# A change to a kernel

A Trainium2 kernel in raw Bass for eight cores. Each change is traced through the code before it is run; then its result is given, and at the end why.

## The inputs

From the reference program:

~~~python
kernel_name = 'mk_seq_preln_d1_jaxref_2048_523892'
def setup_inputs(seed: int = 0):
    np.random.seed(seed)
    _w = jnp.asarray
    def _L0_attn_setup():
        import jax, jax.numpy as jnp
        import numpy as np
        DIM = 2048
        N_HEAD = 16
        HEAD_DIM = DIM // N_HEAD
        key = jax.random.key(seed)
        k1, k2, k3 = jax.random.split(key, 3)
        B, N = (8, 4096)
        x = jax.random.normal(k1, (B, N, DIM), dtype=jnp.float32)
        w_qkv = jax.random.normal(k2, (3 * DIM, DIM), dtype=jnp.float32) * DIM ** (-0.5)
        w_proj = jax.random.normal(k3, (DIM, DIM), dtype=jnp.float32) * DIM ** (-0.5)
        return {'x': x, 'w_qkv': w_qkv, 'w_proj': w_proj}
    _L0_attn_in = _L0_attn_setup()
    def _L0_ffn_setup():
        import jax, jax.numpy as jnp
        import numpy as np
        LHS_BITS = 8
        RHS_BITS = 8
        def fake_quant(x, bits, axes):
            qmax = 2.0 ** (bits - 1) - 1.0
            amax = jnp.max(jnp.abs(x), axis=axes, keepdims=True)
            scale = jnp.where(amax > 0, amax / qmax, jnp.ones_like(amax))
            q = jnp.clip(jnp.round(x / scale), -qmax, qmax) * scale
            return x + jax.lax.stop_gradient(q - x)
        key = jax.random.key(seed)
        k1, k2, k3 = jax.random.split(key, 3)
        B, S, D, F = (4, 2048, 2048, 2048)
        x = jax.random.normal(k1, (B, S, D), dtype=jnp.float32)
        kernel = jax.random.normal(k2, (D, F), dtype=jnp.float32) * (1.0 / np.sqrt(D))
        bias = jax.random.normal(k3, (F,), dtype=jnp.float32) * 0.02
        return {'x': x, 'kernel': kernel, 'bias': bias}
    _L0_ffn_in = _L0_ffn_setup()
    _d = {
        "L0_attn_x": _L0_attn_in["x"],
        "L0_attn_w_qkv": _L0_attn_in["w_qkv"],
        "L0_attn_w_proj": _L0_attn_in["w_proj"],
        "L0_ffn_kernel": _L0_ffn_in["kernel"],
        "L0_ffn_bias": _L0_ffn_in["bias"],
    }
    _x0 = _d["L0_attn_x"]
    _d["L0_attn_x"] = jax.random.normal(jax.random.fold_in(jax.random.key(seed), 1), (1, 8192, 2048), dtype=_x0.dtype)
    del _x0
    return _d
~~~

## The kernel

This version passes the check below. Parts that the changes do not touch are left out, as marked.

~~~python
import numpy as np
import ml_dtypes
import concourse.bass as bass
import concourse.mybir as mybir
from concourse.bass_utils import run_bass_kernel_spmd
# ... lines 6 to 12 stand in the diff
NL, D, H, HD, E = 1024, 2048, 16, 128, 6144
NT, NC, NE, NG = 8, 16, 48, 32
SCALE = float(HD) ** -0.5
EPS = 1e-5
# ... lines 17 to 33 stand in the diff
NS = Y0 + 32
YORD = ([(k, u) for u in range(4) for k in range(2)]
        + [(k, u) for k in range(2, NT) for u in range(4)])
YIDX = {ku: y for y, ku in enumerate(YORD)}
# ... lines 38 to 102 stand in the diff
    xqT = A("xqT", [128, 16384], BF16, offset=32768)
    yI = A("yI", [128, 16384], I16, offset=32768)
    xr = A("xr", [128, 16384], F32, offset=65536)
    kq = [A(f"kq{u}", [128, 8192], BF16,
            offset=16384 if u == 0 else 131072 + 16384 * (u - 1))
# ... lines 108 to 117 stand in the diff
    C_BN2 = [48, 72]
    C_MV = [96 + 2 * t for t in range(8)]
    C_RS = [112 + t for t in range(8)]
    C_NB = [120 + t for t in range(8)]
# ... lines 122 to 126 left out
    C_NMU = [212 + t for t in range(8)]
# ... lines 128 to 130 left out
    C_RR = [244 + t for t in range(8)]
# ... lines 132 to 134 left out
    C_RY = [276 + t for t in range(8)]
# ... lines 136 to 142 stand in the diff
            sems[name] = nc.semaphore(name).__enter__()
            cnt[name] = 0
        return sems[name]
    def inc(instr, name, k=1):
        h = S_(name)
        instr.then_inc(h, k)
        cnt[name] += k
        return (name, cnt[name])
    def wt(eng, handle):
        eng.wait_ge(S_(handle[0]), handle[1])
# ... lines 153 to 167 left out
    def qkv_dst(e, h):
        T = (qT, kT, vT)[e // 16]
        return T.rearrange("p (x i t) -> p i x t", x=512, i=16, t=2)[
            :, e % 16, 256 * h:256 * h + 256, :]
# ... lines 172 to 177 left out
    def piece_dst(t, i):
        n0 = 128 * (t % 4) + 32 * i
        return aT.rearrange("p (h c n) -> p h c n", h=2, c=NC)[:, 1, :, n0:n0 + 32]
    def piece_cols(t):
# ... lines 182 to 187 stand in the diff
        else:
            eng.wait_ge(S_("qEvS"), j // 2 + 1)
    with nc.Block() as blk:
        @blk.sync
        def _(sync):
            for t in range(NT):
                inc(sync.dma_start(xbuf[t][:, :],
                                   d_xatt[128 * t:128 * (t + 1), :]),
                    f"xL{t}", 16)
# ... lines 197 to 229 stand in the diff
                    V8[b % 2].rearrange("p (c n) -> p c n", c=NC),
                    vT[:, 2048 * b:2048 * (b + 1)]), f"vT{b}", 16)
            def l_transpose(b):
                sync.wait_ge(S_("lQ"), 2 * b + 2)
# ... lines 234 to 248 stand in the diff
                    sync.wait_ge(S_("yRg"), 1)
                inc(sync.dma_start(
                    d_out[128 * k:128 * (k + 1), :].rearrange(
# ... lines 252 to 258 stand in the diff
            l_transpose(1)
            v_transpose(7)
            l_transpose(2)
            sync.wait_ge(S_("tO"), NG)
# ... lines 263 to 272 stand in the diff
            out_store(1)
# ... lines 274 to 285 left out
            sync.wait_ge(S_("oS"), 16 * (NT + 4))
# ... lines 287 to 295 stand in the diff
                                     2048 * i:2048 * (i + 1)]),
                    f"wpL{u}", 16)
# ... lines 298 to 306 left out
            def rstd4(t):
                g.wait_ge(S_("aVar"), t + 1)
                _, m2, rs, nb = piece_cols(t)
                h = inc(g.tensor_tensor(rs, m2[:, :, 1],
                                        cc(C_NHALF).broadcast_to([128, 4]),
# ... lines 312 to 346 stand in the diff
            h = inc(g.tensor_scalar(tt[k % 3][:, 1024:2048], y_int(k)[:, 1024:2048],
                                    cc(C_SY[k]), None, ALU.mult), "gS")
# ... lines 349 to 351 left out
        def _(s):
            def norm(t):
                s.wait_ge(S_("aRs"), 2 * t + 2)
                inc(s.activation(abuf[t % 4][:, :], xbuf[t][:, :], AF.Identity,
                                 bias=cc(C_NB[t]), scale=cc(C_RS[t])), "aN")
            def norm4(t):
                s.wait_ge(S_("aRs4"), 2 * (t - VT) + 2)
                s.wait_ge(S_("aT"), 2 * (t - 3))
                _, _, rs, nb = piece_cols(t)
                for i in range(4):
                    cs = slice(512 * i, 512 * (i + 1))
                    inc(s.activation(abuf[t % 4][:, cs], xbuf[t][:, cs], AF.Identity,
                                     bias=nb[:, i:i + 1], scale=rs[:, i:i + 1]), "aN4")
            def at_evac(t):
                s.wait_ge(S_("aT"), 2 * t + 2)
                src = pH[1][:, :].rearrange("p (c n) -> p c n", c=8)
                inc(s.copy(at_dst(t, 1), src), "aEvS")
# ... lines 369 to 388 stand in the diff
                    s.wait_ge(S_("vTr"), g - 1)
                for j in range(4):
                    cs = slice(128 * j, 128 * (j + 1))
# ... lines 392 to 394 left out
                inc(i, "sEx")
# ... lines 396 to 402 stand in the diff
                           neg[:, :].unsqueeze(1).broadcast_to([128, 4, 128])), "sMk")
# ... lines 404 to 412 left out
            def l_center(b, h):
                cs = slice(1024 * h, 1024 * (h + 1))
# ... lines 415 to 448 left out
            q_evac(2)
# ... lines 450 to 463 stand in the diff
                b, r = (sl - L0) // LP, (sl - L0) % LP
                if 0 <= b < NT:
# ... lines 466 to 485 left out
            s.wait_ge(S_("yS"), NT)
# ... lines 487 to 491 left out
        def _(v):
# ... lines 493 to 507 left out
            def norm(t):
                v.wait_ge(S_("aRs"), t + 5)
                v.wait_ge(S_("aT"), 2 * (t - 3))
# ... lines 511 to 547 left out
            def at_evac(t, both=False):
                v.wait_ge(S_("aT"), 2 * t + 1)
                src = pH[0][:, :].rearrange("p (c n) -> p c n", c=8)
                inc(v.tensor_copy(at_dst(t, 0), src), "aEvV")
                if both:
                    v.wait_ge(S_("aT"), 2 * t + 2)
                    src = pH[1][:, :].rearrange("p (c n) -> p c n", c=8)
                    inc(v.tensor_copy(at_dst(t, 1), src), "aEvS")
# ... lines 556 to 563 stand in the diff
                else:
                    inc(v.tensor_copy(qkv_dst(e, h), qkv_src(j)), "qEvV")
# ... lines 566 to 570 left out
            def bias_quant():
                v.wait_ge(S_("bL"), 16)
                h = inc(v.reduce_max(cc(C_KA), bia[:, :], AX.X,
                                     apply_absolute_value=True), "vS")
                wt(v, h)
                h = scale_of(cc(C_KA), cc(C_KS), cc(C_KR), "vS")
                wt(v, h)
                h = inc(v.tensor_scalar(bia[:, :], bia[:, :],
                                        cc(C_KR), MAGIC, ALU.mult, ALU.add),
                        "vS")
# ... lines 581 to 591 stand in the diff
                h = inc(v.tensor_reduce(
                    kSm[:, 0:4], kMT.rearrange("p (j n) -> p j n", j=4), AX.X,
                    ALU.max), "vS")
                wt(v, h)
                for q in range(1, 4):
                    h = inc(v.tensor_copy(kSm[0:32, 4 * q:4 * q + 4],
                                          kSm[32 * q:32 * q + 32, 0:4]), "vS")
                wt(v, h)
                h = inc(v.tensor_reduce(
                    kSm[0:32, 16:20],
                    kSm[0:32, 0:16].rearrange("p (q j) -> p j q", q=4), AX.X,
                    ALU.max), "vS")
                wt(v, h)
                h = inc(v.tensor_scalar(kSm[0:32, 20:24], kSm[0:32, 16:20], Q,
                                        GUARD, ALU.mult, ALU.max), "vS")
                wt(v, h)
                h = inc(v.reciprocal(kSm[0:32, 24:28], kSm[0:32, 20:24]), "vS")
                wt(v, h)
                for q in range(1, 4):
                    h = inc(v.tensor_copy(kSm[32 * q:32 * q + 32, 20:28],
                                          kSm[0:32, 20:28]), "vS")
                wt(v, h)
                h = inc(v.tensor_copy(
                    kE.rearrange("p (j n) -> p j n", j=8),
# ... lines 616 to 636 stand in the diff
                    cc(C_NM[g % 2], 4),
                    pF[3 + g % 2].rearrange("p (j n) -> p j n", j=4), AX.X,
                    ALU.max, negate=True), "vMx")
            def a_recip(g):
# ... lines 641 to 643 left out
                inc(v.reciprocal(cc(C_RD[g % 2], 4), cc(C_DEN[g % 2], 4)),
                    "vRc")
            def a_transp(g):
                v.wait_ge(S_("gNm"), g + 1)
                if g >= 2:
                    v.wait_ge(S_("tO"), g - 1)
                inc(v.transpose(aTT[g % 2][:, :], Ebuf[g % 2][:, :]), "vTr")
            def p_evac(b, u):
                v.wait_ge(S_("pMM"), 4 * b + u + 1)
# ... lines 653 to 680 left out
            def l_quant(b, h):
                cs = slice(1024 * h, 1024 * (h + 1))
# ... lines 683 to 687 left out
            def y_evac(k, u):
                y = YIDX[(k, u)]
                v.wait_ge(S_("yMM"), y + 1)
# ... lines 691 to 703 stand in the diff
                scale_of(cc(C_YM[k % 2]), cc(C_SY[k]), cc(C_RY[k]), "yS")
# ... lines 705 to 734 left out
# ... lines 735 to 752 stand in the diff
# ... lines 753 to 762 left out
# ... lines 763 to 770 stand in the diff
                            h_y0 = inc(v.reduce_max(
                                cc(C_YM[k % 2] + 1), tt[k % 3][:, 0:1024], AX.X),
# ... lines 773 to 796 left out
            for h2, (f0, f1) in enumerate(LASTF):
                if h2 == 2:
# ... lines 799 to 802 left out
                    h_y4 = inc(v.tensor_scalar(cc(C_YM[k % 2]), cc(C_YM[k % 2]), Q,
                                               GUARD, ALU.mult, ALU.max), "vS")
                v.wait_ge(S_("yMM"), 4 * NT + h2)
# ... lines 806 to 812 stand in the diff
# ... lines 813 to 830 left out
        def _(tn):
            def a_transpose(t):
                tn.wait_ge(S_("aN"), t + 1)
                for hb in range(2):
# ... lines 835 to 841 left out
                    inc(tr, "aT")
            def q_part(j, c0, c1):
# ... lines 844 to 855 stand in the diff
                if c1 == NC:
# ... lines 857 to 863 stand in the diff
# ... lines 864 to 867 left out
# ... lines 868 to 885 stand in the diff
                    c0 = 512 * g + 128 * j
                    mm = tn.matmul(out, qT[:, c0:c0 + 128], kT[:, c0:c0 + 128],
                                   start=False, stop=True, skip_group_check=True)
                inc(mm, "tS")
            def av(g):
# ... lines 891 to 895 left out
                for j in range(4):
                    cs = slice(128 * j, 128 * (j + 1))
# ... lines 898 to 902 left out
            def p_part(b, u, c0, c1):
                f = P0 + 4 * b + u
                if c0 == 0:
# ... lines 906 to 909 left out
                    if f - 3 < P0:
                        wait_job_evac(tn, NQ + f - 3)
# ... lines 912 to 923 left out
            def y_part(k, u, c0, c1):
                y = YIDX[(k, u)]
                if c0 == 0:
                    if u == 0:
                        tn.wait_ge(S_(f"lT{k}"), 16)
                    if k == 0:
                        tn.wait_ge(S_(f"kqL{u}"), 16)
# ... lines 931 to 936 left out
                    if y >= 4:
                        tn.wait_ge(S_("yEv"), y - 3)
# ... lines 939 to 947 left out
            def y_last():
                k, u = NT - 1, 3
                w = kq[u].rearrange("p (f c n) -> p c f n", f=4, c=NC, n=128)
                for h, (f0, f1) in enumerate(LASTF):
                    if h == 0:
                        tn.wait_ge(S_("yEv"), 4 * NT - 4)
# ... lines 954 to 997 left out
# ... lines 998 to 1004 stand in the diff
# ... lines 1005 to 1021 left out
def _host_inputs(L0_attn_x, L0_attn_w_qkv, L0_attn_w_proj, L0_ffn_kernel,
# ... lines 1023 to 1029 left out
    Wk = np.asarray(L0_ffn_kernel, dtype=np.float32).reshape(NC, 128, NC, 128)
# ... lines 1031 to 1037 stand in the diff
    neg = m.astype(BF)
# ... lines 1039 to 1073 left out
~~~

## The check

Each version is built for the chip and then run in the instruction-level simulator with its race detector on. The run must end, and the outputs must be finite and agree with the reference within bounds. A version can fail by a data race, a semaphore race, a deadlock, NaN or inf, wrong values, a read of memory that it has not written, or a refusal by the build. The simulator fills memory that was never written with NaN and refuses most reads of bytes that still belong to an earlier tile.

## Change 1, to the kernel above

~~~diff
--- before.py
+++ after.py
@@ -6,7 +6,9 @@
 BF = ml_dtypes.bfloat16
 F32 = mybir.dt.float32
 BF16 = mybir.dt.bfloat16
+F16 = mybir.dt.float16
 I16 = mybir.dt.int16
+I8 = mybir.dt.int8
 AF = mybir.ActivationFunctionType
 ALU = mybir.AluOpType
 AX = mybir.AxisListType
@@ -17,17 +19,17 @@
 GUARD = 1e-30
 Q = 1.0 / 127.0
 MAGIC = 12582912.0
-NW = 6
-HEADE = 4
-TAILE = NW
-PREP0, PREPN = 8, 4
+NW, NX = 6, 4
+HEADE, SE0, NP = 4, 6, 18
+TAILE = NE - SE0 - 2 * NP
 VT = 6
 JOBS = ([(e, 0) for e in range(HEADE)] + [(e, 1) for e in range(HEADE)]
-        + [(e, h) for e in range(HEADE, NE - TAILE) for h in range(2)]
+        + [(e, h) for e in range(HEADE, SE0) for h in range(2)]
         + [(e, 0) for e in range(NE - TAILE, NE)]
         + [(e, 1) for e in range(NE - TAILE, NE)])
 NJ = len(JOBS)
 JIDX = {jb: j for j, jb in enumerate(JOBS)}
+NH = 2 * SE0
 NQ = NJ - TAILE
 P0 = TAILE
 Y0 = P0 + 32
@@ -38,65 +40,90 @@
 L0, LP = P0 + 5, 6
 LASTF = ((0, 2), (2, 3), (3, 4))
 LASTC = ((1536, 1792), (1792, 2048), (0, 512), (512, 1024), (1024, 1536))
-WP_WITH = {20: (0, 0), 23: (0, 1), 26: (1, 0), 29: (1, 1), 41: (0, 2), 42: (0, 3),
-           43: (1, 2), 44: (1, 3), 45: (2, 0), 46: (2, 1), 47: (2, 2)}
 SLOTB = (0, 1, 5)
 def _qbank(j):
-    if j == 10:
-        return 5
     if j >= NQ:
         return SLOTB[(j - NQ) % 3]
-    return j % 5 if j < NQ - 10 else j % 3
+    if j >= NH:
+        return (j - NH) % 3
+    return {10: 5, 11: 3}.get(j, j % 5)
 QBANK = [_qbank(j) for j in range(NJ)]
 QPREV = [max([i for i in range(j) if QBANK[i] == QBANK[j]], default=None)
          for j in range(NJ)]
+def wslot(e):
+    if e < NW:
+        return e
+    if e < NW + NX:
+        return e
+    return (e - NW - NX) % NW
+def wcount(e):
+    return 16 * (1 + sum(wslot(i) == wslot(e) for i in range(e)))
+def prod(p, m):
+    if p == 0 and m in (2, 5):
+        return 1 if m == 2 else 2
+    if m in (2, 5):
+        return 7 * p - 5 + (4 if m == 2 else 5)
+    o = {1: 1, 4: 2, 3: 3, 7: 6, 6: 7}[m]
+    if p == NP - 1 and m in (7, 6):
+        o -= 2
+    return 2 + 7 * p + o
+def panel_steps(p):
+    return (0, 1) if p < 2 else (1 + (p % 3 == 0) + (p % 6 == 1), 1)
 def build_program():
-    nc = bass.Bass("TRN2", target_bir_lowering=False)
+    nc = bass.Bass("TRN2", target_bir_lowering=False,
+                   dynamic_dma_scratch_size=8192)
     d_xatt = nc.dram_tensor("x_att", [NL, D], F32, kind="ExternalInput").ap()
     d_xres = nc.dram_tensor("x_res", [NL, D], F32, kind="ExternalInput").ap()
     d_wqkv = nc.dram_tensor("wqkv", [128 * NE, D], F32, kind="ExternalInput").ap()
     d_wp = nc.dram_tensor("wp", [512, 8192], F32, kind="ExternalInput").ap()
     d_wk = nc.dram_tensor("wk", [D, D], F32, kind="ExternalInput").ap()
     d_bias = nc.dram_tensor("bias", [1, D], F32, kind="ExternalInput").ap()
-    d_ident = nc.dram_tensor("ident", [128, 128], BF16, kind="ExternalInput").ap()
+    d_ident = nc.dram_tensor("ident", [128, 128], F16, kind="ExternalInput").ap()
     d_neg = nc.dram_tensor("neg", [128, 128], BF16, kind="ExternalInput").ap()
     d_out = nc.dram_tensor("out", [NL, D], F32, kind="ExternalOutput").ap()
-    d_kq = nc.dram_tensor("kq_spill", [512, 8192], BF16).ap()
+    d_kq = nc.dram_tensor("kq_spill", [512, 8192], I8).ap()
+    d_ks = nc.dram_tensor("ks_spill", [1, D], F32).ap()
     d_bq = nc.dram_tensor("bq_spill", [1, D], F32).ap()
-    BASE = 16640
+    BASE = 8448
     def A(name, shape, dt, offset):
         return nc.alloc_sbuf_tensor_at(name, shape, dt, offset=BASE + offset)
-    aT = A("aT", [128, 16384], BF16, offset=0)
+    aT = A("aT", [128, 16384], F16, offset=0)
     qT = A("qT", [128, 16384], BF16, offset=32768)
     kT = A("kT", [128, 16384], BF16, offset=65536)
     vT = A("vT", [128, 16384], BF16, offset=98304)
     wpq = [A(f"wpq{u}", [128, 8192], BF16,
-             offset=131072 + 16384 * u) for u in range(4)]
-    wqb = [A(f"wqb{i}", [128, 2048], BF16, offset=180224 + 4096 * i)
-           for i in range(NW)]
+             offset=131072 + 16384 * u if u < 3 else 188416) for u in range(4)]
+    wqb = [A(f"wqb{i}", [128, 2048], BF16,
+             offset=180224 + 4096 * i if i < NW else 98304 + 4096 * (i - NW))
+           for i in range(NW + NX)]
+    sA = {m: A(f"sA{m}", [128, 4096], F16, offset=o)
+          for m, o in ((1, 131072), (6, 139264), (7, 147456))}
+    wS = {m: A(f"wS{m}", [128, 1024], BF16, offset=o)
+          for m, o in ((2, 155648), (5, 157696), (6, 159744), (7, 161792),
+                       (1, 208896))}
+    part = [A(f"part{i}", [128, 512], F32, offset=216800 + 2048 * i)
+            for i in range(2)]
     Ebuf = [A(f"Ebuf{i}", [128, 512], BF16, offset=204800 + 1024 * i)
             for i in range(2)]
     aTT = [A(f"aTT{i}", [128, 512], BF16, offset=206848 + 1024 * i)
            for i in range(2)]
-    ident = A("ident", [128, 128], BF16, offset=210944)
+    ident = A("ident", [128, 128], F16, offset=210944)
     neg = A("neg", [128, 128], BF16, offset=211200)
     cols = A("cols", [128, 312], F32, offset=211456)
     xbuf = [A(f"xbuf{t}", [128, 2048], F32,
               offset=(131072 + 8192 * t) if t < 6 else (65536 + 8192 * (t - 6)))
             for t in range(NT)]
-    abuf = [A(f"abuf{i}", [128, 2048], BF16, offset=81920 + 4096 * i)
+    abuf = [A(f"abuf{i}", [128, 2048], F16, offset=81920 + 4096 * i)
             for i in range(4)]
     wkf = [A(f"wkf{i}", [128, 2048], F32, offset=163840 + 8192 * i)
            for i in range(2)]
-    kqr = [A(f"kqr{i}", [128, 2048], BF16, offset=155648 + 4096 * i)
+    kqr = [A(f"kqr{i}", [128, 2048], I8, offset=212704 + 2048 * i)
            for i in range(2)]
-    wkz = A("wkz", [128, 2048], F32, offset=139264)
     bia = A("bia", [128, 2048], F32, offset=65536)
     kM = A("kM", [128, 128], F32, offset=204800)
     kMT = A("kMT", [128, 128], F32, offset=205312)
     kE = A("kE", [128, 256], F32, offset=205824)
-    kRow = [A(f"kRow{i}", [128, 256], F32, offset=206848 + 2048 * i)
-            for i in range(2)]
+    kRow = A("kRow", [128, 256], F32, offset=206848)
     kSm = A("kSm", [128, 32], F32, offset=207872)
     hst = A("hst", [128, 256], F32, offset=204800)
     sT = qT
@@ -108,10 +135,11 @@
           for u in range(4)]
     V8 = [A(f"V8{i}", [128, 2048], BF16, offset=4096 * i) for i in range(2)]
     zb = A("zb", [128, 2048], F32, offset=8192)
-    qx = A("qx", [128, 2048], BF16, offset=196608)
+    qx = A("qx", [128, 2048], BF16, offset=180224)
     bqb = A("bqb", [128, 2048], F32, offset=0)
-    tt = [A(f"tt{i}", [128, 2048], F32,
-            offset=180224 + 8192 * i if i < 2 else 200704) for i in range(3)]
+    ksb = A("ksb", [128, 2048], F32, offset=212704)
+    tt = [A(f"tt{i}", [128, 2048], F32, offset=184320 + 8192 * i)
+          for i in range(3)]
     def cc(i, n=1):
         return cols[:, i:i + n]
     C_BN = [0, 24]
@@ -136,7 +164,7 @@
     C_EPS = 284
     C_NHALF = 285
     pF = [nc.alloc_psum_tensor(f"pF{i}", [128, 512], F32) for i in range(6)]
-    pH = [nc.alloc_psum_tensor(f"pH{i}", [128, 1024], BF16) for i in range(2)]
+    pH = [nc.alloc_psum_tensor(f"pH{i}", [128, 1024], F16) for i in range(2)]
     sems, cnt = {}, {}
     def S_(name):
         if name not in sems:
@@ -182,6 +210,19 @@
         c0 = 96 + 32 * (t - VT)
         m2 = hst[:, c0:c0 + 8].rearrange("p (i k) -> p i k", i=4)
         return c0, m2, hst[:, c0 + 8:c0 + 12], hst[:, c0 + 12:c0 + 16]
+    def pair_cols(p):
+        return SE0 + 2 * p, SE0 + 2 * p + 1
+    def pair_scale(p):
+        return SCALE if SE0 + 2 * p < 16 else 1.0
+    def bank_src(i):
+        return pF[i][:, :].rearrange("p (x t) -> p x t", x=256, t=2)
+    def part_src(p):
+        return part[p % 2].rearrange("p (x t) -> p x t", x=256, t=2)
+    def w_half(p, i, h):
+        return wqb[wslot(pair_cols(p)[i])][:, 1024 * h:1024 * (h + 1)]
+    def wait_pair_loaded(eng, p):
+        for e in pair_cols(p):
+            eng.wait_ge(S_(f"wL{wslot(e)}"), wcount(e))
     def wait_job_evac(eng, j):
         if j % 2 == 0:
             eng.wait_ge(S_("qEvV"), j // 2 + 1)
@@ -197,33 +238,38 @@
                 if t == 0:
                     inc(sync.dma_start(ident[:, :], d_ident[:, :]), "cL", 16)
             inc(sync.dma_start(neg[:, :], d_neg[:, :]), "cN", 16)
-            sync.wait_ge(S_("qMM"), 4)
+            sync.wait_ge(S_("qMM"), 8)
             inc(sync.dma_start(wkf[0][:, :], d_wk[0:128, :]), "kL0", 16)
             inc(sync.dma_start(wkf[1][:, :], d_wk[128:256, :]), "kL1", 16)
-            sync.wait_ge(S_("qMM"), 5)
             inc(sync.dma_start(bia[:, :], d_bias.partition_broadcast(128)),
                 "bL", 16)
-            sync.wait_ge(S_("bQ"), 1)
-            inc(sync.dma_start(d_bq[:, :], bia[0:1, :]), "bSt", 16)
             for ft in range(NC):
-                sync.wait_ge(S_("kZ"), ft + 1)
+                if ft == 1:
+                    sync.wait_ge(S_("bQ"), 1)
+                    inc(sync.dma_start(d_bq[:, :], bia[0:1, :]), "bSt", 16)
+                sync.wait_ge(S_("kQ"), ft + 1)
                 if ft + 2 < NC:
                     inc(sync.dma_start(
                         wkf[ft % 2][:, :],
                         d_wk[128 * (ft + 2):128 * (ft + 3), :]),
                         f"kL{ft % 2}", 16)
                 u, f4 = ft // 4, ft % 4
-                sync.wait_ge(S_("kQ"), ft + 1)
                 inc(sync.dma_start(
                     d_kq[128 * u:128 * (u + 1), 2048 * f4:2048 * (f4 + 1)],
                     kqr[ft % 2][:, :]), f"kSp{ft % 2}", 16)
+                inc(sync.dma_start(d_ks[:, 128 * ft:128 * (ft + 1)],
+                                   kRow[0:1, 0:128]), "kRs", 16)
             def v_transpose(b):
                 if b == 0:
                     sync.wait_ge(S_("qEvV"), NQ // 2)
                     sync.wait_ge(S_("qEvS"), NQ // 2)
+                    sync.wait_ge(S_("sC11"), NP)
+                    sync.wait_ge(S_("sC21"), NP)
                 elif b == 4:
                     sync.wait_ge(S_("qEvV"), NJ // 2)
                     sync.wait_ge(S_("qEvS"), NJ // 2)
+                    sync.wait_ge(S_("sC12"), NP)
+                    sync.wait_ge(S_("sC22"), NP)
                 if b >= 2:
                     sync.wait_ge(S_("tO"), 4 * b - 4)
                 inc(sync.dma_start_transpose(
@@ -234,15 +280,6 @@
                 inc(sync.dma_start_transpose(
                     xqT[:, 2048 * b:2048 * (b + 1)].rearrange(
                         "p (c n) -> p c n", c=NC), qx[:, :]), f"lT{b}", 16)
-            def kq_load(u):
-                if u == 0:
-                    sync.wait_ge(S_("kSp0"), 128)
-                    sync.wait_ge(S_("kSp1"), 128)
-                    sync.wait_ge(S_("qMM"), NJ)
-                else:
-                    sync.wait_ge(S_("pMM"), 28 + u)
-                inc(sync.dma_start(kq[u][:, :], d_kq[128 * u:128 * (u + 1), :]),
-                    f"kqL{u}", 16)
             def out_store(k):
                 sync.wait_ge(S_("yR"), k + 1)
                 if k == NT - 2:
@@ -252,7 +289,6 @@
                         "p (h c) -> p h c", h=2), xr_tile(k)), "oS", 16)
             for b in range(5):
                 v_transpose(b)
-            kq_load(0)
             l_transpose(0)
             v_transpose(5)
             v_transpose(6)
@@ -263,10 +299,10 @@
             sync.wait_ge(S_("bSt"), 16)
             inc(sync.dma_start(bqb[:, :], d_bq.partition_broadcast(128)),
                 "bqL", 16)
-            kq_load(1)
+            sync.wait_ge(S_("kRs"), 16 * NC)
+            inc(sync.dma_start(ksb[:, :], d_ks.partition_broadcast(128)),
+                "ksL", 16)
             l_transpose(3)
-            kq_load(2)
-            kq_load(3)
             l_transpose(4)
             out_store(0)
             l_transpose(5)
@@ -287,9 +323,9 @@
         @blk.gpsimd
         def _(g):
             def wq_load(e):
-                inc(g.dma_start(wqb[e % NW][:, :],
+                inc(g.dma_start(wqb[wslot(e)][:, :],
                                 d_wqkv[128 * e:128 * (e + 1), :]),
-                    f"wL{e % NW}", 16)
+                    f"wL{wslot(e)}", 16)
             def wp_load(u, i):
                 inc(g.dma_start(wpq[u][:, 2048 * i:2048 * (i + 1)],
                                 d_wp[128 * u:128 * (u + 1),
@@ -312,35 +348,92 @@
                                         ALU.pow), "aRs4")
                 wt(g, h)
                 inc(g.tensor_tensor(nb, m2[:, :, 0], rs, ALU.mult), "aRs4")
+            def w_sums(p):
+                wait_pair_loaded(g, p)
+                if p >= 1:
+                    g.wait_ge(S_("sMM"), prod(p - 1, 5))
+                inc(g.tensor_tensor(wS[2][:, :], w_half(p, 1, 0), w_half(p, 1, 1),
+                                    ALU.add), "wSg")
+                inc(g.tensor_tensor(wS[5][:, :], w_half(p, 0, 0), w_half(p, 0, 1),
+                                    ALU.add), "wSg")
+                if p >= 1:
+                    g.wait_ge(S_("sMM"), prod(p - 1, 1))
+                inc(g.tensor_tensor(wS[1][:, :], w_half(p, 0, 0), w_half(p, 1, 1),
+                                    ALU.add), "wSg")
+            def kq_load(u):
+                if u == 0:
+                    g.wait_ge(S_("kSp0"), 128)
+                    g.wait_ge(S_("kSp1"), 128)
+                    g.wait_ge(S_("qMM"), NJ)
+                else:
+                    g.wait_ge(S_("pMM"), 28 + u)
+                inc(g.dma_start(kq[u][:, :], d_kq[128 * u:128 * (u + 1), :],
+                                max_dma_last_dim=2048), f"kqL{u}", 16)
             g.wait_ge(S_("vNh"), 1)
             rstd(0)
-            for e in range(NE):
+            for e in range(NW):
                 if e < 5:
                     g.wait_ge(S_(f"xL{e + 1}"), 16)
-                if e >= NW:
-                    g.wait_ge(S_("qMM"), JIDX[(e - NW, 1)] + 1)
                 wq_load(e)
                 if e < 5:
                     rstd(e + 1)
                 if e == 5:
                     rstd4(6)
                     rstd4(7)
-                if e == 41:
-                    g.wait_ge(S_("kSp0"), 128)
-                    g.wait_ge(S_("kSp1"), 128)
-                if e in WP_WITH:
-                    wp_load(*WP_WITH[e])
+            for e in range(NW, NW + NX):
+                wq_load(e)
+            for e in range(2):
+                g.wait_ge(S_("qMM"), JIDX[(e, 1)] + 1)
+                wq_load(e + NW + NX)
+            w_sums(0)
+            for e in range(2, NW):
+                g.wait_ge(S_("qMM"), JIDX[(e, 1)] + 1)
+                wq_load(e + NW + NX)
+            for p in range(1, NP + 1):
+                if p < NP:
+                    w_sums(p)
+                e = NW + NX + NW + 2 * (p - 3)
+                if p >= 3 and e < NE:
+                    g.wait_ge(S_("wSg"), 3 * p)
+                    g.wait_ge(S_("wSd"), 2 * p)
+                    g.wait_ge(S_("sMM"), prod(p - 1, 3))
+                    wq_load(e)
+                    wq_load(e + 1)
+            g.wait_ge(S_("sMM"), prod(NP - 1, 1))
+            wp_load(0, 0)
+            wp_load(0, 1)
+            g.wait_ge(S_("sMM"), prod(NP - 1, 6))
+            wp_load(0, 2)
+            wp_load(0, 3)
+            for i in range(4):
+                wp_load(1, i)
+            g.wait_ge(S_("kQ"), NC - 1)
+            wp_load(2, 0)
+            wp_load(2, 1)
+            g.wait_ge(S_("kQ"), NC)
+            wp_load(2, 2)
+            wp_load(2, 3)
             def norm(n):
                 g.wait_ge(S_("vRc"), n + 1)
                 e3 = Ebuf[n % 2].rearrange("p (j n) -> p j n", j=4)
                 rb = cc(C_RD[n % 2], 4).unsqueeze(2).broadcast_to([128, 4, 128])
                 inc(g.tensor_tensor(e3, e3, rb, ALU.mult), "gNm")
-            wp_load(2, 3)
             for n in range(NG):
                 norm(n)
                 if n < 4:
                     g.wait_ge(S_("qMM"), JIDX[(NE - TAILE + n, 1)] + 1)
                     wp_load(3, n)
+                if n == 16:
+                    kq_load(0)
+            for u in range(1, 4):
+                kq_load(u)
+            g.wait_ge(S_("bqL"), 16)
+            for y in range(4 * (NT - 1)):
+                k, u = YORD[y]
+                cs = slice(512 * u, 512 * (u + 1))
+                g.wait_ge(S_("yEv"), y + 1)
+                inc(g.tensor_tensor(tt[k % 3][:, cs], tt[k % 3][:, cs], bqb[:, cs],
+                                    ALU.add), "yB")
             k = NT - 2
             g.wait_ge(S_("yZ"), k + 1)
             h1 = xr_half(k, 1)
@@ -369,20 +462,28 @@
             def q_evac(j):
                 e, h = JOBS[j]
                 s.wait_ge(S_("qMM"), j + 1)
-                if e == 16:
-                    s.wait_ge(S_("bSt"), 16)
                 if e < 16:
                     inc(s.activation(qkv_dst(e, h), qkv_src(j), AF.Copy,
                                      scale=SCALE), "qEvS" if j % 2 else "qEvV")
                 else:
                     inc(s.copy(qkv_dst(e, h), qkv_src(j)), "qEvS")
-            def k_round(ft):
-                s.wait_ge(S_("kSc"), ft + 1)
-                if ft >= 1:
-                    s.wait_ge(S_("kQ"), ft)
-                inc(s.activation(wkz.rearrange("p (c n) -> p c n", c=NC),
-                                 wkf[ft % 2].rearrange("p (n c) -> p c n", c=NC),
-                                 AF.Copy, bias=MAGIC), "kZ")
+            def c_early(p):
+                st = 3 * (p % 2)
+                e1, e2 = pair_cols(p)
+                if e1 == 16:
+                    s.wait_ge(S_("bSt"), 16)
+                s.wait_ge(S_("sMM"), prod(p, 4))
+                inc(s.activation(qkv_dst(e2, 0), bank_src(st + 1), AF.Copy,
+                                 scale=pair_scale(p)), "sC21")
+                s.wait_ge(S_("sMM"), prod(p, 3))
+                inc(s.activation(qkv_dst(e1, 1), bank_src(st + 2), AF.Copy,
+                                 scale=pair_scale(p)), "sC12")
+            def m2_copy(p):
+                s.wait_ge(S_("sMM"), prod(p, 2))
+                if p >= 2:
+                    s.wait_ge(S_("sC22"), p - 1)
+                inc(s.activation(part[p % 2][:, :], pF[3 * (p % 2) + 1][:, :],
+                                 AF.Copy, scale=pair_scale(p)), "sE2")
             def exps(g):
                 s.wait_ge(S_("vMx"), g + 1)
                 if g >= 2:
@@ -396,7 +497,9 @@
             def mask(g):
                 if g == 0:
                     s.wait_ge(S_("cN"), 16)
-                    s.wait_ge(S_("qEvV"), (NQ - 10) // 2)
+                    s.wait_ge(S_("sT"), NP)
+                if g == 1:
+                    s.wait_ge(S_("sC11"), NP)
                 if g >= 2:
                     s.wait_ge(S_("sEx"), g - 1)
                 inc(s.copy(pF[3 + g % 2].rearrange("p (j n) -> p j n", j=4),
@@ -450,14 +553,17 @@
             norm4(6)
             q_evac(3)
             norm4(7)
-            for j in range(4, NQ):
-                if j % 2 == 1:
-                    q_evac(j)
-                ft, ph = (j - PREP0) // PREPN, (j - PREP0) % PREPN
-                if ph == 3 and 0 <= ft < NC:
-                    k_round(ft)
-                if j in (NQ - 5, NQ - 3):
-                    mask((j - NQ + 5) // 2)
+            for j in range(5, NH, 2):
+                q_evac(j)
+            m2_copy(0)
+            for p in range(NP):
+                c_early(p)
+                if p + 1 < NP:
+                    m2_copy(p + 1)
+            for j in range(NH + 1, NQ, 2):
+                q_evac(j)
+                if j >= NQ - 3:
+                    mask((j - NQ + 3) // 2)
             for sl in range(NS + 2):
                 if 1 <= sl <= TAILE and (NQ + sl - 1) % 2 == 1:
                     q_evac(NQ + sl - 1)
@@ -556,8 +662,6 @@
             def q_evac(j):
                 e, h = JOBS[j]
                 v.wait_ge(S_("qMM"), j + 1)
-                if e == 16:
-                    v.wait_ge(S_("bSt"), 16)
                 if e < 16:
                     inc(v.tensor_scalar(qkv_dst(e, h), qkv_src(j), SCALE, None,
                                         ALU.mult), "qEvV")
@@ -581,11 +685,12 @@
                 wt(v, h)
                 inc(v.tensor_scalar(bia[:, :], bia[:, :], MAGIC,
                                     cc(C_KS), ALU.subtract, ALU.mult), "bQ")
-            def k_scale(ft):
+            def k_max(ft):
                 v.wait_ge(S_(f"kL{ft % 2}"), 16 * (ft // 2 + 1))
                 w3 = wkf[ft % 2].rearrange("p (n c) -> p n c", c=NC)
-                h = inc(v.reduce_max(kM[:, :], w3, AX.X,
-                                     apply_absolute_value=True), "vS")
+                return inc(v.reduce_max(kM[:, :], w3, AX.X,
+                                        apply_absolute_value=True), "vS")
+            def k_scale(ft, h):
                 wt(v, h)
                 h = inc(v.transpose(kMT[:, :], kM[:, :]), "vS")
                 wt(v, h)
@@ -616,21 +721,80 @@
                     kSm[:, 20:28].unsqueeze(2).broadcast_to([128, 8, 32])),
                     "vS")
                 wt(v, h)
-                return inc(v.transpose(kRow[ft % 2][:, :], kE[:, :]), "vS")
-            def k_mult(ft, h):
-                wt(v, h)
-                w3 = wkf[ft % 2].rearrange("p (n c) -> p n c", c=NC)
-                rb = kRow[ft % 2][:, 128:256].unsqueeze(2).broadcast_to([128, 128, NC])
-                inc(v.tensor_tensor(w3, w3, rb, ALU.mult), "kSc")
-            def k_quant(ft):
-                v.wait_ge(S_("kZ"), ft + 1)
+                if ft >= 1:
+                    v.wait_ge(S_("kRs"), 16 * ft)
+                return inc(v.transpose(kRow[:, :], kE[:, :]), "vS")
+            def k_quant(ft, h):
+                wt(v, h)
                 if ft >= 2:
                     v.wait_ge(S_(f"kSp{ft % 2}"), 16 * (ft // 2))
+                w3 = wkf[ft % 2].rearrange("p (n c) -> p n c", c=NC)
+                rb = kRow[:, 128:256].unsqueeze(2).broadcast_to([128, 128, NC])
+                inc(v.tensor_tensor(kqr[ft % 2].rearrange("p (c n) -> p n c", c=NC),
+                                    w3, rb, ALU.mult), "kQ")
+            def k_step(i, h):
+                ft = i // 3
+                if i % 3 == 0:
+                    return k_max(ft)
+                if i % 3 == 1:
+                    return k_scale(ft, h)
+                k_quant(ft, h)
+            def x_sum(m):
+                a11, a21, a12, a22 = (aT[:, 4096 * i:4096 * (i + 1)]
+                                      for i in range(4))
+                if m == 4:
+                    v.wait_ge(S_("qMM"), NH)
+                    v.wait_ge(S_("vSx"), 3)
+                out, i0, i1, op = {
+                    1: (sA[1][:, :], a11, a22, ALU.add),
+                    6: (sA[6][:, :], a11, a12, ALU.add),
+                    7: (sA[7][:, :], a21, a22, ALU.add),
+                    4: (a21, a21, a11, ALU.subtract),
+                    3: (a12, a12, a22, ALU.subtract)}[m]
+                inc(v.tensor_tensor(out, i0, i1, op), "vSx")
+            def x_back(h):
+                a11, a21, a12, a22 = (aT[:, 4096 * i:4096 * (i + 1)]
+                                      for i in range(4))
+                v.wait_ge(S_("sMM"), prod(NP - 1, 3 if h else 4))
+                if h:
+                    inc(v.tensor_tensor(a12, a12, a22, ALU.add), "vXb")
+                else:
+                    inc(v.tensor_tensor(a21, a21, a11, ALU.add), "vXb")
+            def w_diffs(p):
+                wait_pair_loaded(v, p)
+                if p >= 1:
+                    v.wait_ge(S_("sMM"), prod(p - 1, 6))
+                inc(v.tensor_tensor(wS[6][:, :], w_half(p, 1, 0), w_half(p, 0, 0),
+                                    ALU.subtract), "wSd")
+                inc(v.tensor_tensor(wS[7][:, :], w_half(p, 0, 1), w_half(p, 1, 1),
+                                    ALU.subtract), "wSd")
+            def m5_add(p):
+                v.wait_ge(S_("sMM"), prod(p, 5))
+                v.wait_ge(S_("sE2"), p + 1)
                 inc(v.scalar_tensor_tensor(
-                    kqr[ft % 2].rearrange("p (c n) -> p c n", c=NC),
-                    wkz.rearrange("p (c n) -> p c n", c=NC), MAGIC,
-                    kRow[ft % 2][:, 0:128].unsqueeze(1).broadcast_to([128, NC, 128]),
-                    ALU.subtract, ALU.mult), "kQ")
+                    part[p % 2][:, :], pF[3 * (p % 2) + 2][:, :], pair_scale(p),
+                    part[p % 2][:, :], ALU.mult, ALU.add), "sWp")
+            def m1_sub(p):
+                v.wait_ge(S_("sMM"), prod(p, 1))
+                v.wait_ge(S_("sWp"), p + 1)
+                inc(v.scalar_tensor_tensor(
+                    part[p % 2][:, :], pF[3 * (p % 2)][:, :], pair_scale(p),
+                    part[p % 2][:, :], ALU.mult, ALU.subtract), "sT")
+            def c_late(p, i):
+                e1, e2 = pair_cols(p)
+                if i == 0:
+                    if e1 == 16:
+                        v.wait_ge(S_("bSt"), 16)
+                    v.wait_ge(S_("sMM"), prod(p, 7))
+                    v.wait_ge(S_("sT"), p + 1)
+                    inc(v.scalar_tensor_tensor(
+                        qkv_dst(e1, 0), bank_src(3 * (p % 2) + 1), pair_scale(p),
+                        part_src(p), ALU.mult, ALU.add), "sC11")
+                else:
+                    v.wait_ge(S_("sMM"), prod(p, 6))
+                    inc(v.scalar_tensor_tensor(
+                        qkv_dst(e2, 1), bank_src(3 * (p % 2) + 2), pair_scale(p),
+                        part_src(p), ALU.mult, ALU.add), "sC22")
             def row_max(g):
                 v.wait_ge(S_("tS"), g + 1)
                 inc(v.tensor_reduce(
@@ -691,13 +855,17 @@
                 if u == 0:
                     v.wait_ge(S_("lSx"), k + 1)
                 if k == 0 and u == 0:
-                    v.wait_ge(S_("bqL"), 16)
+                    v.wait_ge(S_("ksL"), 16)
                 cs = slice(512 * u, 512 * (u + 1))
                 return inc(v.scalar_tensor_tensor(
                     tt[k % 3][:, cs], pF[y % 4][:, :], cc(C_SX[k]),
-                    bqb[:, cs], ALU.mult, ALU.add), "yEv")
-            def y_scale(k, h):
-                wt(v, h)
+                    ksb[:, cs], ALU.mult, ALU.mult), "yEv")
+            def y_bias(h, cs):
+                wt(v, h)
+                t7 = tt[(NT - 1) % 3][:, cs]
+                return inc(v.tensor_tensor(t7, t7, bqb[:, cs], ALU.add), "vS")
+            def y_scale(k):
+                v.wait_ge(S_("yB"), YIDX[(k, 3)] + 1)
                 h = inc(v.reduce_max(cc(C_YM[k % 2]), tt[k % 3][:, :], AX.X),
                         "vS")
                 wt(v, h)
@@ -735,18 +903,40 @@
             x_transp(6)
             x_transp(7)
             v.wait_ge(S_("qEvV"), 2)
-            for j in range(4, NQ):
+            for j in range(4, NH, 2):
+                q_evac(j)
+                if j >= 6:
+                    x_sum({6: 1, 8: 6, 10: 7}[j])
+            x_sum(4)
+            w_diffs(0)
+            x_sum(3)
+            m5_add(0)
+            k, h = 0, None
+            for p in range(NP):
+                if p:
+                    w_diffs(p)
+                m1_sub(p)
+                for _ in range(panel_steps(p)[0]):
+                    h = k_step(k, h)
+                    k += 1
+                if p + 1 < NP:
+                    m5_add(p + 1)
+                else:
+                    x_back(0)
+                    x_back(1)
+                c_late(p, 0)
+                for _ in range(panel_steps(p)[1]):
+                    h = k_step(k, h)
+                    k += 1
+                c_late(p, 1)
+                if p == 2:
+                    bias_quant()
+            for j in range(NH, NQ):
                 if j % 2 == 0:
                     q_evac(j)
-                ft, ph = (j - PREP0) // PREPN, (j - PREP0) % PREPN
-                if ph == 0 and 0 <= ft < NC:
-                    h_ks = k_scale(ft)
-                if ph == 1 and 1 <= ft <= NC:
-                    k_quant(ft - 1)
-                if ph == 2 and 0 <= ft < NC:
-                    k_mult(ft, h_ks)
-                if j == PREP0 + 1:
-                    bias_quant()
+                while k < 3 * NC and (k - 3 * NC + 6) <= 2 * (j - NH):
+                    h = k_step(k, h)
+                    k += 1
             for sl in range(NS + 1):
                 if sl < NG:
                     row_max(sl)
@@ -763,8 +953,10 @@
                 if Y0 <= f < NS - 1:
                     k, u = YORD[f - Y0]
                     h_ev = y_evac(k, u)
-                    if u == 3 and k < NT - 1:
-                        y_scale(k, h_ev)
+                    if f > Y0 and YORD[f - Y0 - 1][1] == 3:
+                        y_scale(YORD[f - Y0 - 1][0])
+                    if k == NT - 1:
+                        h_ev = y_bias(h_ev, slice(512 * u, 512 * (u + 1)))
                     if k == NT - 1 and u >= 1:
                         if u == 1:
                             wt(v, h_ev)
@@ -806,7 +998,8 @@
                 cs = slice(1536 + 128 * f0, 1536 + 128 * f1)
                 h_ev = inc(v.scalar_tensor_tensor(
                     tt[k % 3][:, cs], pF[3 + h2][:, 0:128 * (f1 - f0)], cc(C_SX[k]),
-                    bqb[:, cs], ALU.mult, ALU.add), "yEv")
+                    ksb[:, cs], ALU.mult, ALU.mult), "yEv")
+                h_ev = y_bias(h_ev, cs)
                 wt(v, h_ev)
                 h_y2 = inc(v.reduce_max(cc(C_YM[k % 2] + 3 + h2),
                                         tt[k % 3][:, cs], AX.X), "vS")
@@ -844,12 +1037,22 @@
                 e, h = JOBS[j]
                 if c0 == 0:
                     if h == 0:
-                        tn.wait_ge(S_(f"wL{e % NW}"), 16 * (e // NW + 1))
+                        tn.wait_ge(S_(f"wL{wslot(e)}"), wcount(e))
                     if QPREV[j] is not None:
                         wait_job_evac(tn, QPREV[j])
+                    if j == NH:
+                        tn.wait_ge(S_("sT"), NP - 1)
+                    elif j == NH + 1:
+                        tn.wait_ge(S_("sC11"), NP - 1)
+                    elif j == NH + 2:
+                        tn.wait_ge(S_("sC22"), NP - 1)
+                    elif j == NQ + 2:
+                        tn.wait_ge(S_("sC22"), NP)
                 for c in range(c0, c1):
+                    if c == NC // 2 and j in (NH, NQ):
+                        tn.wait_ge(S_("vXb"), 1 if j == NH else 2)
                     mm = tn.matmul(pF[QBANK[j]][:, :],
-                                   wqb[e % NW][:, 128 * c:128 * (c + 1)],
+                                   wqb[wslot(e)][:, 128 * c:128 * (c + 1)],
                                    aT[:, 8192 * h + 512 * c:
                                       8192 * h + 512 * (c + 1)],
                                    start=(c == 0), stop=(c == NC - 1))
@@ -857,7 +1060,7 @@
                     inc(mm, "qMM")
             def q_tiles(j, t0, t1, a=0, b=NC):
                 e, h = JOBS[j]
-                tn.wait_ge(S_(f"wL{e % NW}"), 16)
+                tn.wait_ge(S_(f"wL{wslot(e)}"), 16)
                 if t0 == 0 and QPREV[j] is not None:
                     wait_job_evac(tn, QPREV[j])
                 if 4 * h + t1 <= VT:
@@ -868,18 +1071,73 @@
                 for c in range(a, b):
                     c0 = 8192 * h + 512 * c
                     mm = tn.matmul(pF[QBANK[j]][:, 128 * t0:128 * t1],
-                                   wqb[e % NW][:, 128 * c:128 * (c + 1)],
+                                   wqb[wslot(e)][:, 128 * c:128 * (c + 1)],
                                    aT[:, c0 + 128 * t0:c0 + 128 * t1],
                                    start=(c == 0), stop=(c == NC - 1))
                 if t1 == 4 and b == NC:
                     inc(mm, "qMM")
+            def product(p, m):
+                st = 3 * (p % 2)
+                a11, x4, x3, a22 = (aT[:, 4096 * i:4096 * (i + 1)]
+                                    for i in range(4))
+                w, x, bank = {
+                    2: (wS[2][:, :], a11, st + 1), 5: (wS[5][:, :], a22, st + 2),
+                    1: (wS[1][:, :], sA[1][:, :], st),
+                    4: (w_half(p, 1, 1), x4, st + 1),
+                    3: (w_half(p, 0, 0), x3, st + 2),
+                    7: (wS[7][:, :], sA[7][:, :], st + 1),
+                    6: (wS[6][:, :], sA[6][:, :], st + 2)}[m]
+                if m == 2:
+                    tn.wait_ge(S_("wSg"), 3 * p + 1)
+                    if p >= 2:
+                        tn.wait_ge(S_("sC11"), p - 1)
+                    else:
+                        wait_job_evac(tn, (6, 9)[p])
+                elif m == 5:
+                    tn.wait_ge(S_("wSg"), 3 * p + 2)
+                    if p >= 2:
+                        tn.wait_ge(S_("sC22"), p - 1)
+                    else:
+                        wait_job_evac(tn, (7, 10)[p])
+                elif m == 1:
+                    tn.wait_ge(S_("wSg"), 3 * p + 3)
+                    if p >= 2:
+                        tn.wait_ge(S_("sT"), p - 1)
+                    else:
+                        wait_job_evac(tn, (5, 11)[p])
+                        tn.wait_ge(S_("vSx"), 1)
+                elif m == 4:
+                    wait_pair_loaded(tn, p)
+                    tn.wait_ge(S_("sE2"), p + 1)
+                    if p == 0:
+                        tn.wait_ge(S_("vSx"), 4)
+                elif m == 3:
+                    tn.wait_ge(S_("sWp"), p + 1)
+                    if p == 0:
+                        tn.wait_ge(S_("vSx"), 5)
+                elif m == 7:
+                    tn.wait_ge(S_("wSd"), 2 * p + 2)
+                    tn.wait_ge(S_("sC21"), p + 1)
+                else:
+                    tn.wait_ge(S_("sC12"), p + 1)
+                first = m in (2, 5, 1)
+                for c in range(NC // 2):
+                    mm = tn.matmul(pF[bank][:, :], w[:, 128 * c:128 * (c + 1)],
+                                   x[:, 512 * c:512 * (c + 1)],
+                                   start=first and c == 0, stop=c == NC // 2 - 1,
+                                   skip_group_check=not first)
+                inc(mm, "sMM")
             def scores(g):
                 if g == 0:
                     tn.wait_ge(S_("qEvV"), NQ // 2)
                     tn.wait_ge(S_("qEvS"), NQ // 2)
+                    tn.wait_ge(S_("sC11"), NP)
+                    tn.wait_ge(S_("sC21"), NP)
                 if g == 16:
                     tn.wait_ge(S_("qEvV"), NJ // 2)
                     tn.wait_ge(S_("qEvS"), NJ // 2)
+                    tn.wait_ge(S_("sC12"), NP)
+                    tn.wait_ge(S_("sC22"), NP)
                 tn.wait_ge(S_("sMk"), g + 1)
                 for j in range(4):
                     out = pF[3 + g % 2][:, 128 * j:128 * (j + 1)]
@@ -998,7 +1256,19 @@
             q_part(8, 14, NC)
             q_part(9, 0, NC)
             q_part(10, 14, NC)
-            for j in range(11, NQ):
+            q_part(11, 0, NC)
+            product(0, 2)
+            product(0, 5)
+            for p in range(NP):
+                product(p, 1)
+                product(p, 4)
+                product(p, 3)
+                if p + 1 < NP:
+                    product(p + 1, 2)
+                    product(p + 1, 5)
+                product(p, 7)
+                product(p, 6)
+            for j in range(NH, NQ):
                 q_part(j, 0, NC)
             for sl in range(NS):
                 if 1 <= sl < NG:
@@ -1031,7 +1301,7 @@
     Wk = np.ascontiguousarray(Wk.transpose(2, 1, 3, 0)).reshape(D, D)
     biasr = np.ascontiguousarray(
         np.asarray(L0_ffn_bias, dtype=np.float32).reshape(1, D))
-    ident = np.eye(128, dtype=np.float32).astype(BF)
+    ident = np.eye(128, dtype=np.float16)
     m = np.full((128, 128), -1e30, dtype=np.float32)
     tok = 2 * (np.arange(128) // 32) + np.arange(128) % 2
     m[tok[:, None] == tok[None, :]] = 0.0
~~~

### Trace

1. The diff in order.
 - Dtypes: F16 and I8 are added; `aT`, `abuf`, `ident`, `pH` become F16; the `d_kq` spill becomes I8.
 - Constants: NW=6, NX=4, SE0=6, NP=18, so TAILE=48-6-36=6. NH=12; jobs are 8+4+12=24=NJ; NQ=18.
 - `wslot`, `wcount`, `prod`, `panel_steps` are new.
 - Scratch becomes 8192, BASE 8448; new `sA`, `wS`, `part`, `ksb`; `kqr`, `tt`, `qx`, `wpq[3]` move.
 - Sync: `kq_load` moves to gpsimd; `ks_spill` store and load are added.
 - Gpsimd: `w_sums`, the load order, `wp_load` placement, and `yB` additions.
 - Scalar: `c_early`, `m2_copy`. Vector: `x_sum`, `w_diffs`, `m5_add`, `m1_sub`, `c_late`, the `k_*` steps, `y_bias`. Tensor: `product`.

2. Space. The highest end is `part[1]`: 216800+2048+2048=220896, plus 8448 gives 229344 bytes. 224 KiB is 229376, so 32 bytes remain. `ksb` ends at 212704+8192=220896, the same. `cols` ends at 211456+1248=212704, exactly where `kqr[0]` begins; `kqr` ends at 216800, where `part` begins. This fits, provided the builder's scratch is the 8192 reserved at the bottom; the old BASE 16640 = 16384+256 matches 8192+256.

3. Overlaps in the panel phase. `wqb` 0..5 lie at 180224..204800, and 6..9 at 98304..114688 inside `vT`. `vT` takes rows e>=32. `qkv_dst` for e%16 strides over i, so it writes across 256*h..+256 of x for all i: a half of `vT`, h=0 covering bytes 0..16384 and h=1 the rest. Slots 6..9 therefore share the h=0 half. Pair p=13 holds e=32,33. Slots 6..9 hold only e=6..9, pairs 0 and 1, last read by `prod(1,6)`. Writes to `vT` by p=13 follow in product order, and `c_early(13)` waits sMM at a far larger count. Closed.

4. Writes to `qT`, `kT` against xbuf and abuf. `kT` is written first by e=16, p=5; `bia` lies at 65536 and `c_early` waits `bSt`. `bias_quant` runs after p==2 on vector and raises `bQ`, then `bSt` comes from sync at ft==1. Sync at ft==0 waits `kQ`>=1. `panel_steps`: p=0:(0,1), p=1:(0,1), p=2:(1,1), so k=4 after p=2 and ft 0 is quantised at i=2, in p=2. Then `bias_quant`, then `bQ`. The DMA at ft==1 follows. Closed. `xbuf[6]`, `xbuf[7]` at 65536..81920: the bias load of 8192 bytes over xbuf[6] waits qMM>=8, whose jobs need the norms. `abuf` occupies 81920..98304, done by then too.

5. `wkf` at 163840..180224 overlies xbuf[4], xbuf[5] (163840, 172032). Same qMM wait; closed as before. `sA[1]` 131072..139264 is xbuf[0], `sA[6]` xbuf[1], `sA[7]` xbuf[2]; `wS` 155648..163840 is xbuf[3]. `x_sum(1)` runs after q_evac(6) on vector, qMM>=7, which covers tiles of half 0 and some of half 1. Readers of xbuf[0..3] are norms long before. `w_sums(0)` writes `wS[2]` after qMM>=JIDX[(1,1)]+1=6, likewise after transposes of all tiles for h=1. `wS[1]` at 208896..210944 is free after `aTT` end 207872+1024=208896. `hst` (204800, 1024 bytes) is `kM`, `kMT` space: k_max first runs after c_late(0,0), long after `norm4`.

6. `x_sum` needs all of `aT`: a11 is aT[:,0:4096]. Layout is h halves of 8192 with c blocks of 512, so index 0 is (h0, c0..7)=A11, 1 is (h0, c8..15), 2 is (h1, c0..7), 3 is (h1, c8..15). The names unpack as a11,a21,a12,a22, with first index k-half, second token half. `x_sum(1)` after qMM>=7 (j=6 is (2,1)): it reads h1 complete. Job 4 is (0,1), and qMM>=7 includes whole jobs. RAW against at_evac on scalar is transitively ordered through the tensor waits. `x_sum(4)` in-place modifies a21 after qMM>=NH and vSx>=3; `x_sum(3)` modifies a12 with a22. x_sum(4) uses a11, unmodified. Closed.

7. Strassen arithmetic, with W as (output e1/e2, k halves): C11=W1h0·a11+W1h1·a21; C21=W2h0·a11+W2h1·a21; C12 likewise with a12,a22.
 M1=(w11+w22)(a11+a22); M2=(w21+w22)a11, and wS[2]=w_half(1,0)+w_half(1,1). M5=(w11+w12)a22. M4=w22(a21-a11), M3=w11(a12-a22). M7=(w12-w22)(a21+a22), M6=(w21-w11)(a11+a12).
 C21=M2+M4: bank st+1 gets M2 then M4. C12=M5+M3 in st+2. C11=M1+M4-M5+M7; bank st+1 after M7 holds M2+M4+M7; part = M1-(M2+M5), sum M1+M4-M5+M7. C22=M1-M2+M3+M6: bank st+2 = M5+M3+M6, part adds M1-M2-M5. Correct. `m1_sub` computes pF*scale minus part: right.

8. Product counts. Order emitted: 2(0)=1, 5(0)=2, then p: 1,4,3 = 3,4,5; 2(1)=6, 5(1)=7; 7=8, 6=9. `prod(0,1)`=3, `prod(0,7)`=2+6=8; `prod(1,2)`=7-5+4=6, `prod(1,5)`=7. p=17: 2+119+4=125 for m 7, total 126=7*18. Correct.

9. PSUM reuse. Bank set 0 = 0,1,2 and 1 = 3,4,5. Early jobs 5..11: banks 0,1,2,3,4,5 (j=10), 3 (j=11). Product(0,2) bank 1 waits job 6; (0,5) bank 2 job 7; (0,1) bank 0 job 5; p=1 uses banks 4,5,3 waiting 9,10,11. All correct. p=2 bank 1 waits sC11>=1, bank 2 sC22>=1, bank 0 sT>=1. Product 4 writes bank 1 after `sE2`, product 3 after `sWp`, product 7 after `sC21`, product 6 after `sC12`. After: NH uses bank (0,1,2); p=17 is odd (banks 3..5) and p=16 banks 0..2, matching NP-1 waits. NQ+2 uses bank 5, waits sC22>=NP; QPREV covers others. Mask(0) touches pF3 with sT>=NP; mask(1) pF4 with sC11>=NP.

10. Deadlock order. Vector at p: w_diffs(p), m1_sub(p), c_late(p,0) (needs product 7), but m5_add(p+1) precedes c_late(p,0); it needs product(p+1,5), issued before product(p,7), and sE2>=p+2, which scalar emits after c_early(p). product(p,3) needs sWp>=p+1, done. product(p+1,2) needs sC11>=p, from c_late(p-1,0). w_diffs(p) waits prod(p-1,6), issued before. m2_copy(p+1) waits sC22>=p. No cycle. x_back after m1_sub(17) waits prod(17,4/3). Good; c_late(17,0) needs product 7, wSd available.

11. Could `m5_add(p+1)` overwrite part still read? part[(p+1)%2] was last read by c_late(p-1,1); m2_copy writes with sC22>=p. Ordered. In-place vector reads of part after m1_sub have semaphore sT; fine.

12. Weight loads. Pair 0 uses e=6,7 in slots 6,7; pair 2 e=10,11 in slots 0,1. `wcount(10)`=32. Loop p>=3: e=16+2(p-3); e=16 has slot 0, last held by e=10 (pair 2), waiting p-1=2: wSg>=9 and wSd>=2*p=6, meaning pair 2's. prod(2,3) last raw use; m4 earlier. Last e at p=18: 46,47. Good. Deadlock: e=42..47 are tail, loaded p=16..18; slot of 42 is (32%6)=2, previous 36, pair 15, fine.

13. K quantisation. The old code rounds by MAGIC; now `k_quant` writes I8 directly, whose conversion must round to nearest; the multiplication by 1/scale stays in ±127. Either rounding lands within a quantum. `kq_load` casts I8 to BF16 on gpsimd, legal for SWDGE. Row scale: `kRs` wait before rewriting kRow; d_ks gets columns 128*ft. `y_evac` multiplies by ksb, then bias.

14. kRow is read by k_quant on vector, and by the DMA; next transpose waits kRs. kM at 204800 overlaps `Ebuf`, `kRow` overlaps `aTT`; kRow 206848..207872 meets kSm at 207872. First exps write Ebuf after scores, which wait qEvV>=9. Vector runs remaining k steps in the j loop: j=17: k-42<=10, k up to 52, so all 48 end. But q_evac(16) precedes the last steps: at j=16 the limit k<=50, so all 48 are done at j=16 or earlier, after q_evac(16). Vector row_max and later follow in vector order; exps waits vMx, hence after k_quant. The kRow DMA read of ft=15 against `aTT[0]` write by a_transp(0), vector: does anything wait kRs>=256? a_transp waits gNm, which needs vRc, sEx. Gpsimd norm follows kQ>=NC only. a_transp(0) writes aTT[0], offset 206848..207872, exactly kRow. The DMA reading kRow[0:1,0:128] was issued after kQ>=16. Nothing printed in the chain (row_max, exps, recip, norm) waits on kRs at 256 before that; v_transpose waits on sync come later. `kq_load(0)` waits kSp and qMM only, at n==16.

15. Is that closed otherwise? Does the first `aTT` writer chain through kSp? a_transp prints: waits gNm, and tO for g>=2. gNm chain: vRc, sEx, tS, sMk. Scores(0) waits qEvV, qEvS, sC. wp_load(2,2) waits kQ>=NC. No kRs or later-sync-DMA wait. Vector instruction order likewise. The old code had kRow at 206848+2048i, read only by vector, so this read is new. Would another line stand in 705–734 or 641–643? Those are unchanged, and could not name kRs, which is a new semaphore.

16. Remaining: `ksb` over kqr/part at 212704 is loaded after kRs>=256, and after l_transpose(2) and tO; kSp and part are long done, though kSp at 128 enters via kq_load; that ordering reaches sync through pMM/lQ. `qx` at 180224 and `tt` over wqb tails come after the jobs.

17. Weighing: the arithmetic, product counts and banks close. The unwaited DMA read of `kRow` against the write of `aTT[0]` stays open; with a race detector that works from semaphores, it is reported irrespective of timing. The forecast is a data race on bytes 206848..207360 of partition 0.

Verdict before the run: it fails with a data race (chance of passing: 22 in 100).

### Result

The version failed with a data race.

~~~text
RaceCondition: Single-core race (core 0)
WRITE(aTT0_73) without proper synchronization with prior op READ(kRow_98) that updates kRs to 256, but this WRITE only waited on kRs >= 240. The prior op is SDMA packets on HWDGE queue of SP (qSPDynamicHW) engines 0 (#59 on engine 0).
Prior Instruction I-197 :  SP DMACopy out=[dt.float32@ks_spill_set+1920:[[128, 1], [1, 128]]] in=[dt.float32@kRow_98_set:[[256, 1], [1, 128]]] queue=qSPDynamicHW mode=Copy oob_is_err=True cce_op=AluOpType.bypass single_packet=False ant_dge_precooked=True  update:S[kRs]+=16
Current Instruction I-2241 : DVE StreamTranspose out=[dt.bfloat16@aTT0_73_set:[[512, 128], [1, 512]]] in=[dt.bfloat16@Ebuf0_71_set:[[512, 128], [1, 512]]]  update:S[vTr]++1
~~~

## Trying a fix

Steps 14, 15 and 17 found this fault: `aTT0` is written by I-2241 while I-197, the ft=15 `d_ks` store, may still read `kRow`. Vector waited only for `kRs` 240; `a_transp(0)`, the first overlying write, must wait for 256.

~~~diff
--- before.py
+++ after.py
@@ -809,4 +809,6 @@
                     "vRc")
             def a_transp(g):
+                if g == 0:
+                    v.wait_ge(S_("kRs"), 16 * NC)
                 v.wait_ge(S_("gNm"), g + 1)
                 if g >= 2:
~~~

Sixteen stores add 16 each, so 256 includes the last `kRow` read, and later vector writes there follow the wait. Sync issues that store before its attention transposes and needs only `kQ` at 16, which vector has already signalled, so no cycle appears. No space is added. The remaining risk is a later fault in the moved spill, `ksb`, bias or int8 path that this race hid; the printed orderings there appear to close. Chance of passing: 77 in 100.

The patched version passed the check.

The patched version passed, so the race is gone and the simulator found no later fault; it was not run on a chip. The patch cures the fault: vector now waits for the last scale store before it writes `aTT[0]`. It gives up only vector's freedom to run past that point while the store is unfinished, and no part of the change. The same wait in gpsimd ahead of `norm(0)` would also do, through `gNm`.

## Why change 1 failed

The rule is that the read of a buffer by a DMA that sync issued ends, for a compute engine that reuses the bytes and has waited for no later DMA of that queue, at the full count of its completion semaphore. It comes from the message, and the Trainium skill's DMA page agrees: the completion semaphore is the ordering a kernel has, and only its full increment tells that the DMA is done.

Before the change the two buffers already overlapped, but only vector instructions read `kRow`, so vector order and its waits sufficed.

A chip could be harmed: if the read is late, some or all of the last 128 scales in `ks_spill` become bf16 attention data. That was not run, and a long gap may hide it.

The trace in hindsight. The forecast was right. Steps 14 and 15 decided it. Three side claims are false. Step 14, "`q_evac(16)` precedes the last steps": the panels run 41 steps, and jobs 12 to 15 raise `k` to 43, 45, 47 and 48, so the last step ends at j = 15, before `q_evac(16)`. Step 5, "some of half 1": `qMM` at 7 includes the whole jobs (0, 1) and (1, 1), so half 1 is complete, as step 6 says. Step 3, "last read by `prod(1,6)`": product 6 reads `wS[6]`, not a `wqb` slot; the last product to read slots 6 to 9 is `prod(1,3)`, through `w_half(p, 0, 0)`, and the step's conclusion still holds. Step 13's rounding of the I8 write is a guess. The pass of the patched version answers the doubts about space, banks, product counts and values for the simulator.

To carry over. When a change lets a DMA read a buffer that only one engine used before, look for a wait on that DMA's final count ahead of every later tenant of those bytes; a wait inside the loop for the transfer before, as here, covers all transfers but the last.
